# A change to a kernel

A Trainium2 kernel in raw Bass. Each change is traced through the code before it is run; then its result is given, and at the end why.

## The inputs

The reference program's inputs, by name, type and shape:

~~~text
x: float32 [3125, 64]
src: int32 [100000]
dst: int32 [100000]
edge_type_100: int32 [100000]
L0_gnn_W1: float32 [64, 64]
L0_gnn_b1: float32 [64]
L0_gnn_g1: float32 [64]
L0_gnn_be1: float32 [64]
L0_gnn_rm1: float32 [64]
L0_gnn_rv1: float32 [64]
L0_gnn_W2: float32 [64, 64]
L0_gnn_b2: float32 [64]
L0_gnn_g2: float32 [64]
L0_gnn_be2: float32 [64]
L0_gnn_rm2: float32 [64]
L0_gnn_rv2: float32 [64]
L1_gnn_W1: float32 [128, 128]
L1_gnn_b1: float32 [128]
L1_gnn_W2: float32 [128, 64]
L1_gnn_b2: float32 [64]
L2_gnn_init_rel: float32 [100, 64]
L2_gnn_c1_w_in: float32 [64, 128]
L2_gnn_c1_w_out: float32 [64, 128]
L2_gnn_c1_w_loop: float32 [64, 128]
L2_gnn_c1_w_rel: float32 [64, 128]
L2_gnn_c1_loop_rel: float32 [1, 64]
L2_gnn_c1_bias: float32 [128]
L2_gnn_c1_gamma: float32 [128]
L2_gnn_c1_beta: float32 [128]
L2_gnn_c2_w_in: float32 [128, 64]
L2_gnn_c2_w_out: float32 [128, 64]
L2_gnn_c2_w_loop: float32 [128, 64]
L2_gnn_c2_w_rel: float32 [128, 64]
L2_gnn_c2_loop_rel: float32 [1, 128]
L2_gnn_c2_bias: float32 [64]
L2_gnn_c2_gamma: float32 [64]
L2_gnn_c2_beta: float32 [64]
L3_gnn_W: float32 [64, 64]
L3_gnn_b: float32 [64]
L3_gnn_gamma: float32 [64]
L3_gnn_beta: float32 [64]
~~~

## The kernel

This version passes the check below. Parts that the changes do not touch are left out, as marked.

~~~python
from contextlib import ExitStack
import numpy as np
import concourse.bass as bass
from concourse import mybir
F32 = mybir.dt.float32
BF16 = mybir.dt.bfloat16
I32 = mybir.dt.int32
I16 = mybir.dt.int16
U16 = mybir.dt.uint16
ALU = mybir.AluOpType
ACT = mybir.ActivationFunctionType
AX = mybir.AxisListType
P = 128
NODES = 3125
BLOCKS = 25
LO = NODES // BLOCKS
D = 64
EDGES = 100000
HALF = EDGES // 2
HC = 392
COLS = 2 * HC
# ... lines 22 to 36 stand in the diff
RING4 = 4
QUADS = 98
NQ = 2 * QUADS
# ... lines 40 to 42 left out
WIN = 20
WC = WIN * BLOCKS
# ... lines 45 to 49 left out
SRC_RING = 6
BANKS_USED = 7
AT_ONCE = 28
# ... lines 53 to 57 left out
SEEN = NW * NQ
BLOCKS5 = 5
EVEN = LO // 16 * 16
# ... lines 61 to 67 stand in the diff
    im0 = im.copy()
    im[:, 0] = np.cos(np.pi * np.arange(d))
    fwd = np.concatenate([re, im], 1)
    neg = -re
    neg[:, 0] = im[:, 0]
    rel = np.concatenate([re, im0, neg], 1)
# ... lines 74 to 77 left out
def constants():
# ... lines 79 to 84 left out
    c[:, 3 * P + 3] = 1
    c[:, 3 * P + 8:3 * P + 8 + BLOCKS] = np.arange(BLOCKS)
# ... lines 87 to 93 stand in the diff
    return out
class Signal:
    def __init__(self, ctx, nc, name):
        self.sem = ctx.enter_context(nc.semaphore(name))
        self.base = 0
class Chain:
    def __init__(self, eng, signal):
        self.eng, self.of, self.n, self.turn = eng, signal, signal.base, 0
    def __call__(self, ins):
        self.n += 1
        ins.then_inc(self.of.sem, 1)
        self.eng.wait_ge(self.of.sem, self.n + self.turn)
# ... lines 106 to 108 left out
    def close(self):
        self.of.base = self.n
def gnn_stack(nc, a, out):
    ctx = ExitStack()
    with ctx:
        used = {}
        def sb(name, shape, dt, c=ctx):
            used[name] = used.get(name, 0) + 1
            if used[name] > 1:
                name = f"{name}_{used[name]}"
            return c.enter_context(nc.sbuf_tensor(name, shape, dt))
        def signal(name):
            return Signal(ctx, nc, name)
        psum = ctx.enter_context(nc.psum_tensor("psum", [P, 8 * BANK], F32))
        load = signal("load")
        store = signal("store")
        vec = signal("vec")
# ... lines 126 to 163 left out
        def together():
            return Stage(running[0]) if running else nc.Block()
# ... lines 166 to 168 left out
        left_d = nc.dram_tensor("adj_left", [LO, BLOCKS * PITCH], BF16, kind="Internal").ap()
        table_d = {d: nc.dram_tensor(f"gather_table{d}", [2 * NODES, d], F32, kind="Internal").ap()
# ... lines 171 to 176 stand in the diff
        quad_end = cst[:, 3 * P + 8 + BLOCKS:3 * P + 8 + BLOCKS + NQ]
        first_node = cst[:, 3 * P + 8 + BLOCKS + NQ:]
        deg_half = sb("deg_half", [LO, BUCKETS], F32)
        deg_in = sb("deg_in", [LO, BLOCKS], F32)
        ones_f = sb("ones_f", [P, P], F32)
# ... lines 182 to 190 left out
        rec = sb("rec", [P, COLS, 4], I16, records)
        row_i = sb("row_i", [P, COLS], I32, records)
# ... lines 193 to 197 left out
        def send_records(first, past):
            @running[0].gpsimd
            def _(pool):
                for c in range(first, past):
                    if c % HC == 0:
                        pool.wait_ge(ranked.sem, c // HC + 1)
                        pool.wait_ge(store.sem, store.base)
                    nc.gpsimd.indirect_dma_start(
                        rec_d[c // HC], bass.IndirectOffsetOnAxis(ap=row_i[:, c:c + 1], axis=0),
                        rec[:, c, :], None).then_inc(sent.sem, 16)
        sort = ExitStack()
        with sort:
            src_i = sb("src_i", [P, COLS], I32, sort)
            dst_i = sb("dst_i", [P, COLS], I32, sort)
            typ_i = sb("typ_i", [P, COLS], I32, sort)
            src_f = sb("src_f", [P, COLS], F32, sort)
            key = sb("key", [P, COLS], F32, sort)
            tmp = sb("tmp", [P, COLS], F32, sort)
            run = sb("run", [P, COLS], F32, sort)
            runs = sb("runs", [P, RUNS, HC], F32, sort)
            picked = sb("picked", [P, 2, BLOCKS, HC], F32, sort)
            sq_key = sb("sq_key", [P, RUNS, HC], F32, sort)
# ... lines 220 to 230 stand in the diff
                sb(n, [QUADS, 2, QE], F32, sort) for n in ("n_src", "n_dst", "n_row", "n_rem", "n_neg", "n_lo", "n_key"))
            n_row_i = sb("n_row_i", [QUADS, 2, QE], I32, sort)
            n_blk = sb("n_blk", [QUADS, 2, QE], F32, sort)
# ... lines 234 to 255 left out
            with together() as block:
                @block.sync
                def _(sp):
                    sp.dma_start(cst[:], a["const_small"]).then_inc(load.sem, 16)
# ... lines 260 to 269 left out
                    for t, name in ((nat_src_i, "src"), (nat_dst_i, "dst")):
                        for h in range(2):
# ... lines 272 to 274 left out
                            for rows in (slice(0, QUADS - 2), slice(QUADS - 2, QUADS - 1)):
                                sp.dma_start(t[rows, h, :], full[rows, :]).then_inc(load.sem, 16)
                            sp.dma_start(t[QUADS - 1:QUADS, h, 0:QLAST], rest).then_inc(load.sem, 16)
# ... lines 278 to 281 left out
                    sp.wait_ge(load.sem, load.base + 16 * n)
# ... lines 283 to 286 left out
            with together() as block:
                @block.vector
# ... lines 289 to 303 stand in the diff
                    for k in range(BLOCKS):
                        v.tensor_scalar(picked[:, 0, k, :], key[:, 0:HC], kvals[:, k:k + 1], 0.0, ALU.is_equal, ALU.add,
                                        accum_out=cnt[:, 0, k:k + 1]).then_inc(picked_in[0].sem, 1)
# ... lines 307 to 326 stand in the diff
                        bases(h)
                        dve.wait_ge(picked_in[h].sem, BLOCKS)
                        done = 2 * BLOCKS * h
                        def scan(k):
                            if k >= RUNS:
                                dve.wait_ge(ranking.sem, done + 2 * (k - RUNS) + 3)
                            v.tensor_tensor_scan(runs[:, k % RUNS, :], picked[:, h, k, :], src_f[:, at], base[:, h, k:k + 1],
                                                 ALU.add, ALU.bypass).then_inc(ranking.sem, 1)
# ... lines 335 to 350 left out
                        link(v.tensor_tensor_scan(run[:, at], mask[:, at], mask[:, at], 0.0, ALU.add, ALU.bypass))
                        link(v.scalar_tensor_tensor(mask[:, at], run[:, at], float(SLOTS - 1), mask[:, at], ALU.add, ALU.mult))
                        link(v.tensor_scalar(run[:, at], src_f[:, at], 0.0, None, ALU.is_ge))
# ... lines 354 to 359 stand in the diff
                    link(v.tensor_copy(n_row[:], n_row_i[:]))
                    link(v.scalar_tensor_tensor(n_rem[:], n_row[:], -float(LO), n_src[:], ALU.mult, ALU.add))
# ... lines 362 to 365 left out
                    dve.sem_inc(nat_made.sem, 1)
# ... lines 367 to 382 left out
                def _(pe):
                    for h in range(2):
                        bank = (6 + h) * BANK
# ... lines 386 to 404 left out
                def _(sp):
                    sp.wait_ge(store.sem, store.base)
# ... lines 407 to 441 left out
        block = Stage(running[0])
        @block.gpsimd
        def _(pool):
            nc.gpsimd.iota(iota16[:], pattern=[[1, WC]], base=0, channel_multiplier=0).then_inc(columns_made.sem, 1)
# ... lines 446 to 460 left out
            def _(act):
                nc.scalar.activation(as_f32[:, part_way:],
                                     one_col[0:LO, :].to_broadcast([LO, BLOCKS * PITCH // 2 - part_way]), ACT.Copy, scale=0.0)
# ... lines 464 to 763 left out
                    def _(dve):
                        if_wanted(dve, dve_part)
                    @block.tensor
                    def _(pe):
                        if_wanted(pe, pe_part)
                    @block.scalar
                    def _(act):
                        if_wanted(act, act_part)
                    @block.sync
                    def _(sp):
                        if_wanted(sp, sp_part)
# ... lines 775 to 786 left out
                def _(dve):
                    v = nc.vector
                    v.memset(ones_b[:], 1.0).then_inc(ones_made.sem, 1)
                    v.memset(share[:], 1.0 / QUARTER).then_inc(ones_made.sem, 1)
                    dve.wait_ge(nodes_turned.sem, 1)
                    link = Chain(dve, vec)
                    link(v.tensor_copy(deg_in[:], psum[0:LO, 0:BLOCKS]))
                    link.close()
# ... lines 795 to 833 left out
                def _(act):
                    for bank in range(BANKS):
                        at = slice(bank * BANK, min(bank * BANK + BANK, NODES))
                        act.wait_ge(summed.sem, bank + 1)
                        nc.scalar.copy(degree_rows[:, at], psum[:, at]).then_inc(act_step.sem, 1)
# ... lines 839 to 859 left out
        def dense(adj, parts12, parts3, ident_b, left, room, own, hidden, weights, post, act_post=None, finish=None, save=None, read=None):
            BANKS_IN = 2 if hidden else 4
# ... lines 862 to 1013 left out
                def _(dve):
                    link = Chain(dve, vec)
                    steps(nc.vector, link)
                    link.close()
# ... lines 1018 to 1020 left out
                def _(act):
                    link = Chain(act, act_step)
                    link(step())
                    link.close()
# ... lines 1025 to 1027 left out
                def _(sp):
                    for dst, src in pairs:
                        sp.dma_start(dst, src).then_inc(load.sem, 16)
                    sp.wait_ge(load.sem, load.base + 16 * len(pairs))
# ... lines 1032 to 1035 left out
                def _(sp):
                    for dst, src in pairs:
                        sp.dma_start(dst, src).then_inc(store.sem, 16)
                    sp.wait_ge(store.sem, store.base + 16 * len(pairs))
# ... lines 1040 to 1046 left out
                def _(act):
                    for v, root in zip(vectors, roots):
                        nc.scalar.activation(root[:], v, ACT.Sqrt).then_inc(act_step.sem, 1)
                @block.vector
                def _(dve):
                    link = Chain(dve, vec)
                    for n, (v, root) in enumerate(zip(vectors, roots)):
                        dve.wait_ge(act_step.sem, act_step.base + n + 1)
                        link(nc.vector.reciprocal(v, root[:]))
                    link.close()
# ... lines 1057 to 1084 left out
                        def _(pe):
                            nc.tensor.matmul(psum[0:LO, 0:m], ones_f[0:LO, 0:LO], part_sum[:],
                                             start=True, stop=True).then_inc(pe_step.sem, 1)
                        @block.vector
                        def _(dve):
                            dve.wait_ge(pe_step.sem, pe_step.base + 1)
                            link = Chain(dve, vec)
                            finish(nc.vector, link)
                            link.close()
# ... lines 1094 to 1217 left out
                def _(sp):
                    for dst, src in weights_in:
                        sp.dma_start(dst, src).then_inc(load.sem, 16)
                    sp.wait_ge(load.sem, load.base + 16 * len(weights_in))
# ... lines 1222 to 1233 left out
                def _(act):
                    act.wait_ge(lowered.sem, lowered.base + 1)
                    nc.scalar.activation(half_root[:], dinv_half[:], ACT.Sqrt).then_inc(act_step.sem, 1)
# ... lines 1237 to 1252 left out
            def _(sp):
                sp.wait_ge(kept_adj.sem, 32)
        adj_stack.close()
        RING, DEEP = 8, 16
        gathered = [signal(f"gathered{u}") for u in range(DEEP)]
        typed = [signal(f"typed{u}") for u in range(RING)]
        oh_t_made, oh_s_made = signal("oh_t_made"), signal("oh_s_made")
        rel_done, mult_done, prod_done = signal("rel_done"), signal("mult_done"), signal("prod_done")
        group_done, squared = signal("group_done"), signal("squared")
        AHEAD = 3
        BEHIND = 3
        MANY = 4
        def begin_gathers(d, gx):
            block = Stage(running[0])
            @block.gpsimd
            def _(pool):
                for g in range(GROUPS):
                    if g >= DEEP:
                        pool.wait_ge(mult_done.sem, g - DEEP + 1 + mult_done.base)
                    for k in range(GROUP):
# ... lines 1273 to 1276 left out
                        ).then_inc(gathered[g % DEEP].sem, 16)
        def edge_pass(d, acc, rel_parts, gx):
            W = 3 * d // 2
            RS = 2 * d
            RB = GROUP * RS
            RELS_KEPT = 4 * BANK // RB
            early = min(AHEAD, RELS_KEPT)
            with ExitStack() as c:
                tb = [sb(f"tb{u}", [P, GROUP * P], BF16, c) for u in range(RING)]
                oh_t = [sb(f"oh_t{u}", [P, GROUP * P], BF16, c) for u in range(AHEAD + 1)]
# ... lines 1287 to 1293 stand in the diff
                acc2 = acc.rearrange("p k f -> p (k f)")
# ... lines 1295 to 1301 stand in the diff
                                act.wait_ge(oh_s_made.sem, g + oh_s_made.base)
                            for k in range(GROUP):
                                t = g * GROUP + k
                                sq = nc.scalar.activation(sq_s[:, k, :], iota[:, 0:LO], ACT.Square,
                                                          bias=lo_s[:, t:t + 1], scale=-1.0)
                            sq.then_inc(squared.sem, 1)
                            act.wait_ge(squared.sem, g + 1 + squared.base)
                            nc.scalar.activation(oh_s[g % 4][:], sq_s[:], ACT.Relu, bias=one_col,
                                                 scale=-2.0).then_inc(oh_s_made.sem, 1)
                    @block.sync
                    def _(sp):
                        for g in range(GROUPS):
                            if g >= RING:
                                sp.wait_ge(oh_t_made.sem, g - RING + 1 + oh_t_made.base)
                            sp.dma_start(tb[g % RING][:], types[:, g * GROUP * P:(g + 1) * GROUP * P].to_broadcast([P, GROUP * P])
                                         ).then_inc(typed[g % RING].sem, 16)
                    @block.vector
                    def _(dve):
                        link = Chain(dve, vec)
                        v = nc.vector
                        def type_one_hot(g):
                            dve.wait_ge(typed[g % RING].sem, 16 * (g // RING + 1) + typed[g % RING].base)
                            v.tensor_scalar(oh_t[g % (AHEAD + 1)][:], tb[g % RING][:], part, None,
# ... lines 1325 to 1331 stand in the diff
                            for k in range(GROUP):
                                to = acc2[:, bass.ds(buckets[g % MANY * GROUP + k] * d, d)]
                                link(v.tensor_tensor(to, to, ps_out[g % (BEHIND + 1)][:, k * d:(k + 1) * d], ALU.add))
# ... lines 1335 to 1341 stand in the diff
                                else:
                                    dve.wait_ge(group_done.sem, g - early + 1 + group_done.base)
                                dve.wait_ge(gathered[g % DEEP].sem, 16 * GROUP * (g // DEEP + 1) + gathered[g % DEEP].base)
                                if g >= 1:
                                    dve.wait_ge(prod_done.sem, g + prod_done.base)
                                rel = ps_rel[g % RELS_KEPT].rearrange("p (g w) -> p g w", w=RS)
                                for s in range(2):
                                    mul = v.tensor_tensor(
                                        part_prod[:, :, s, :].rearrange("p g (a f) -> p g a f", a=2),
                                        gx[g % DEEP][:, :, s * d // 2:(s + 1) * d // 2].rearrange("p g (a f) -> p g a f", a=1).to_broadcast([P, GROUP, 2, d // 2]),
                                        rel[:, :, s * d // 2:s * d // 2 + d].rearrange("p g (a f) -> p g a f", a=2),
                                        ALU.mult)
                                mul.then_inc(mult_done.sem, 1)
# ... lines 1355 to 1361 stand in the diff
                                    buckets = load_buckets((g - BEHIND) * GROUP)
                                add_group(g - BEHIND, buckets)
                        link.close()
                    @block.tensor
                    def _(pe):
                        def relations(g):
                            pe.wait_ge(oh_t_made.sem, g + 1 + oh_t_made.base)
                            if g >= RELS_KEPT:
                                pe.wait_ge(mult_done.sem, g - RELS_KEPT + 1 + mult_done.base)
                            for k in range(GROUP):
                                for s in range(3):
                                    mm = nc.tensor.matmul(ps_rel[g % RELS_KEPT][:, k * RS:k * RS + W],
                                                          oh_t[g % (AHEAD + 1)][:, k * P:(k + 1) * P],
                                                          rel_parts[:, s, :], start=(s == 0), stop=(s == 2))
                            return mm
# ... lines 1377 to 1398 stand in the diff
                def _(pe):
                    for j, (to, lhs, rhs, turned_, first) in enumerate(jobs):
                        k, m = to.shape
                        where = psum[first:first + k, j * BANK:j * BANK + m]
                        mm = nc.tensor.transpose(where, lhs, rhs) if turned_ else \
                            nc.tensor.matmul(where, lhs, rhs, start=True, stop=True)
                        mm.then_inc(pe_step.sem, 1)
                @block.vector
                def _(dve):
                    link = Chain(dve, vec)
                    for j, (to, _, _, _, first) in enumerate(jobs):
                        k, m = to.shape
                        dve.wait_ge(pe_step.sem, pe_step.base + j + 1)
                        link(nc.vector.tensor_copy(to, psum[first:first + k, j * BANK:j * BANK + m]))
                    link.close()
# ... lines 1414 to 1418 left out
        def make_tables(n, d, feat, fwd, make_feat):
            with ExitStack() as c3:
                sc = [sb(f"scaled{n}_{hf}", [LO, BLOCKS, d], F32, c3) for hf in range(2)]
                if n == 1:
                    rec_s = sb("rec_s", [P, 2, HT, 4], I16, c3)
                    typ_f = sb("typ_f", [P, 2, HT], F32, c3)
                    typ_t = sb("typ_t", [CH, 2 * NCH, P], BF16, c3)
                with together() as block:
                    if n == 1:
                        @block.gpsimd
                        def _(pool):
                            pool.wait_ge(sent.sem, 16 * COLS)
                            for half in range(2):
                                pool.dma_start(rec_s[:, half, :, :].rearrange("p t w -> p (t w)"),
                                               rec_d[half][0:SLOTS, :].rearrange("(p t) w -> p (t w)", p=P)
                                               ).then_inc(records_in.sem, 16)
                    @block.tensor
                    def _(pe):
                        for c in range(CHUNKS + 1):
                            if n == 1 and c < CHUNKS:
# ... lines 1439 to 1441 left out
                                for j, b in enumerate(blocks):
                                    mm = nc.tensor.transpose(psum[0:d, c % 2 * BANK + j * LO:c % 2 * BANK + (j + 1) * LO],
                                                             x[:, b, :], ident[0:LO, 0:LO])
                                mm.then_inc(feats_turned.sem, 1)
                            if c >= 1:
# ... lines 1447 to 1451 left out
                                for j, b in enumerate(blocks):
                                    mm = nc.tensor.matmul(psum[0:LO, (4 + k % 4) * BANK + j * d:(4 + k % 4) * BANK + (j + 1) * d],
# ... lines 1454 to 1474 left out
                    def _(dve):
# ... lines 1476 to 1484 left out
                        if n == 1:
# ... lines 1486 to 1494 stand in the diff
                        for c in range(CHUNKS):
# ... lines 1496 to 1502 left out
                        if n == 1:
                            for half in range(2):
                                sp.wait_ge(typed_out.sem, (half + 1) * NCH)
                                sp.dma_start(typ_d[half * HT:(half + 1) * HT, :].rearrange("(c t) p -> t c p", t=CH),
                                             typ_t[:, half * NCH:(half + 1) * NCH, :]).then_inc(store.sem, 16)
                        sp.wait_ge(store.sem, store.base + 64 * CHUNKS + (32 if n == 1 else 0))
            for s in (feat_made, spectra_made):
# ... lines 1510 to 1519 stand in the diff
            cols = sb(f"columns{n}", [m, 3], F32, c)
# ... lines 1521 to 1525 left out
            with ExitStack() as c2:
# ... lines 1527 to 1539 left out
                load_all([(dftc[:], a[f"const_dft{d}"]), (wrel[:], a[pre + "w_rel"]),
                          (loop_col[:], a[pre + "loop_rel"].rearrange("a (k b) -> (a k) b", b=1))]
# ... lines 1542 to 1547 stand in the diff
                               + [(w_loop[:], inv, win[:, 2, :], False, 0)]
                               + [(wp[i * d:(i + 1) * d, 0, :] if T == 1 else wp[:, i, :], inv, win[:, i, :], False, i * d if T == 1 else 0)
# ... lines 1550 to 1564 left out
                    def _(dve):
                        link = Chain(dve, vec)
                        split_rel(nc.vector, link)
                        link.close()
                    @block.tensor
                    def _(pe):
                        for k in range(CHUNKS):
                            first, w, _ = chunk(k)
                            if k >= 4:
                                pe.wait_ge(loop_out.sem, k - 3 + loop_out.base)
                            nc.tensor.matmul(psum[0:m, k % 4 * BANK:k % 4 * BANK + w], whole_loop[:], feat[:, first:first + w],
                                             start=True, stop=True).then_inc(loop_done.sem, 1)
                    @block.scalar
                    def _(act):
                        for k in range(CHUNKS):
                            first, w, _ = chunk(k)
                            act.wait_ge(loop_done.sem, k + 1 + loop_done.base)
                            nc.scalar.activation(loop_t[:, first:first + w], psum[0:m, k % 4 * BANK:k % 4 * BANK + w],
                                                 ACT.Identity, bias=cols[:, 0:1], scale=1.0 / 3.0).then_inc(loop_out.sem, 1)
# ... lines 1584 to 1588 left out
            with ExitStack() as c2:
# ... lines 1590 to 1594 left out
                with together() as block:
# ... lines 1596 to 1626 left out
                    def _(pe):
                        for k in range(CHUNKS + 1):
                            if k < CHUNKS:
# ... lines 1630 to 1632 left out
                                for j in range(len(chunk(k)[2])):
                                    for t in range(T):
                                        to = (k % 2 * T + t) * BANK + j * LO
                                        mm = nc.tensor.transpose(psum[:, to:to + LO],
# ... lines 1637 to 1639 left out
                            if k >= 1:
# ... lines 1641 to 1645 left out
                                for t in range(T):
                                    mm = nc.tensor.matmul(psum[0:m, at:at + w], wp[:, t, :], turn[:, (k - 1) % 2, t, 0:w],
# ... lines 1648 to 1665 left out
        with ExitStack() as c:
# ... lines 1667 to 1672 left out
            sc_in = sb("l3_in", [LO, BLOCKS], F32, c)
            tables = ExitStack()
# ... lines 1675 to 1689 stand in the diff
                                                bias=norm1[:, 1:2], scale=norm1[:, 0:1])
                comp_layer(c2, 2, 2 * D, D, y1_t, fwd2[:], rel2[:], y2_t, norm2, None, bent)
# ... lines 1692 to 1713 left out
            with ExitStack() as c2:
# ... lines 1715 to 1719 left out
                with together() as block:
# ... lines 1721 to 1732 left out
                    def _(pe):
                        for k in range(CHUNKS):
                            pe.wait_ge(tanh_made.sem, k + 1)
                            for j, b in enumerate(chunk(k)[2]):
                                mm = nc.tensor.transpose(psum[0:LO, k * BANK + j * D:k * BANK + (j + 1) * D],
                                                         y2_t[:, b * LO:(b + 1) * LO], ident[0:D, 0:D])
                            mm.then_inc(turned_back.sem, 1)
# ... lines 1740 to 1770 left out
                def _(dve):
                    dve.wait_ge(again.sem, 16 * 5)
# ... lines 1773 to 1816 left out
~~~

## The check

Each version is built for the chip and then run in the instruction-level simulator with its race detector on. The run must end, and the outputs must be finite and agree with the reference within bounds. A version can fail by a data race, a semaphore race, a deadlock, NaN or inf, wrong values, a read of memory that it has not written, or a refusal by the build. The simulator fills memory that was never written with NaN and refuses most reads of bytes that still belong to an earlier tile. The race detector takes semaphore waits and drains, with what follows from them, as order. Queue order serves between TensorE's matmuls and transposes, except in the row-tile case below; on another engine it does not order a compute instruction's write after an earlier compute instruction's read, whatever the distance. It also counts as data races, when nothing orders them, two engines on one PSUM bank and 32-partition quadrant, reads included; two matmuls from different row tiles of one tiling mode into one bank and quadrant; and two Pool instructions in which different Q7 cores both read or both write the same 16 partitions, the cores being counted from each operand's start partition. A wait on an engine's compute instruction covers its earlier compute instructions. Most reads of SBUF or PSUM bytes last written under another tensor's name are refused, padding included.

## Change 1, to the kernel above

~~~diff
--- before.py
+++ after.py
@@ -22,15 +22,19 @@
 LAST = HALF - (P - 1) * HC
 UNUSED = P * HC - HALF
 BUCKETS = 2 * BLOCKS
-HT = 416
+HT = 392
 TILES = 2 * HT
 GROUP = 4
 GROUPS = TILES // GROUP
+HS = 416
+SPANS = 2 * HS
+SPAN_GROUPS = SPANS // GROUP
+KEPT = 64
 SLOTS = HT * P
 BANK = 512
 BANKS = -(-NODES // BANK)
 RELS = 100
-CH = 104
+CH = 98
 NCH = HT // CH
 EPS = 1e-5
 QUAD = 4
@@ -61,7 +65,8 @@
 ROWS = (slice(0, EVEN), slice(EVEN, LO))
 assert HT % GROUP == 0 and HT % CH == 0 and NQ % STEP == 0 and PAIRS % AT_ONCE == 0 and PAIRS % BATCH == 0 and QE // 2 < QLAST <= QE
 assert P < NW <= 2 * P and WC <= BANK
-assert HALF // P + BLOCKS <= HT and 0 < LAST <= HC
+assert HALF <= HT * P and -(-HALF // P) + BLOCKS <= HS and 0 < LAST <= HC and HS % GROUP == 0
+assert SPANS - TILES <= KEPT - 3 * GROUP
 def dft(d):
     n = np.arange(d)[:, None] * np.arange(d // 2)[None, :] * (2 * np.pi / d)
     re, im = np.cos(n), -np.sin(n)
@@ -87,7 +92,7 @@
     c[:, 3 * P + 8 + BLOCKS:3 * P + 8 + BLOCKS + NQ] = np.arange(NQ) + 1
     c[:, -2] = q * WIN
     c[:, -1] = (q + P) * WIN
-    out = {"const_small": c}
+    out = {"const_small": c, "const_spans": np.tile(np.arange(HS, dtype=np.float32), (P, 1))}
     for d in (64, 128):
         fwd, rel, inv = dft(d)
         out[f"const_dft{d}"] = np.concatenate([fwd, rel, inv, fwd.T], 1)
@@ -171,6 +176,7 @@
                    for d in (64, 128)}
         cst = sb("cst", [P, 3 * P + 8 + BLOCKS + NQ + 2], F32)
         ident, before = cst[:, 0:P], cst[:, P:2 * P]
+        kept_slots = cst[:, P:P + 2 * (BLOCKS + 1)].rearrange("p (h b) -> p h b", h=2)
         iota = cst[:, 2 * P:3 * P]
         part = cst[:, 3 * P + 2:3 * P + 3]
         kvals = cst[:, 3 * P + 8:3 * P + 8 + BLOCKS]
@@ -220,11 +226,9 @@
             rank = sb("rank", [P, COLS], F32, sort)
             mask = sb("mask", [P, COLS], F32, sort)
             cnt = sb("cnt", [P, 2, BLOCKS], F32, sort)
-            tot_i = sb("tot_i", [P, 2, BLOCKS], I32, sort)
-            nt = sb("nt", [P, 2, BLOCKS], F32, sort)
             base = sb("base", [P, 2, BLOCKS], F32, sort)
             empty = sb("empty", [P, HT, 4], I16, sort)
-            first_tile_f = sb("first_tile_f", [P, 2, BLOCKS], F32, sort)
+            slot_of = sb("slot_of", [P, 2, BLOCKS + 1], F32, sort)
             nat_src_i = sb("nat_src_i", [QUADS, 2, QE], I32, sort)
             nat_dst_i = sb("nat_dst_i", [QUADS, 2, QE], I32, sort)
             n_src, n_dst, n_row, n_rem, n_neg, n_lo, n_key = (
@@ -289,15 +293,14 @@
                 def _(dve):
                     link = Chain(dve, vec)
                     v = nc.vector
-                    def divide(n, lo, block):
+                    def divide(n, block):
                         link(v.tensor_scalar(row_i[:], n, 1.0 / LO, 0.004, ALU.mult, ALU.add))
                         link(v.tensor_copy(tmp[:], row_i[:]))
                         link(v.scalar_tensor_tensor(key[:], tmp[:], -float(LO), n, ALU.mult, ALU.add))
                         link(v.tensor_scalar(mask[:], key[:], 0.0, None, ALU.is_lt))
-                        link(v.scalar_tensor_tensor(lo, mask[:], float(LO), key[:], ALU.mult, ALU.add))
                         link(v.tensor_tensor(block, tmp[:], mask[:], ALU.subtract))
                     link(v.tensor_copy(src_f[:], src_i[:]))
-                    divide(src_f[:], rec[:, :, 0], run[:])
+                    divide(src_f[:], run[:])
                     link(v.tensor_scalar(mask[:], src_f[:], 0.0, None, ALU.is_lt))
                     link(v.scalar_tensor_tensor(key[:], mask[:], 100.0, run[:], ALU.mult, ALU.add))
                     dve.sem_inc(keys_made.sem, 1)
@@ -307,20 +310,18 @@
                     for h in range(2):
                         at = slice(h * HC, (h + 1) * HC)
                         link(v.tensor_scalar(rec[:, at, 1], dst_i[:, at], float(h * NODES), None, ALU.add))
-                        link(v.tensor_scalar(rec[:, at, 3], key[:, at], float(h * BLOCKS), None, ALU.add))
+                        link(v.memset(rec[:, at, 3], 0))
                     link(v.tensor_copy(rec[:, :, 2], typ_i[:]))
+                    link(v.tensor_copy(rec[:, :, 0], src_i[:]))
                     def bases(h):
                         bank = (6 + h) * BANK
                         dve.wait_ge(keys_summed[h].sem, 1)
-                        link(v.tensor_scalar(nt[:, h, :], psum[:, bank + BLOCKS:bank + 2 * BLOCKS], float(P - 1), None, ALU.add))
-                        link(v.tensor_copy(tot_i[:, h, :], nt[:, h, :]))
-                        link(v.tensor_scalar(tot_i[:, h, :], tot_i[:, h, :], 7, None, ALU.arith_shift_right))
-                        link(v.tensor_copy(nt[:, h, :], tot_i[:, h, :]))
-                        link(v.tensor_scalar(nt[:, h, :], nt[:, h, :], 1.0, None, ALU.max))
-                        link(v.tensor_tensor_scan(first_tile_f[:, h, :], nt[:, h, :], nt[:, h, :], 0.0, ALU.add, ALU.bypass))
-                        link(v.tensor_tensor(first_tile_f[:, h, :], first_tile_f[:, h, :], nt[:, h, :], ALU.subtract))
+                        totals = psum[:, bank + BLOCKS:bank + 2 * BLOCKS]
+                        link(v.memset(slot_of[:, h, 0:1], 0.0))
+                        link(v.tensor_copy(slot_of[:, h, 1:], totals))
+                        link(v.tensor_tensor_scan(slot_of[:, h, 1:], slot_of[:, h, 1:], slot_of[:, h, 1:], 0.0, ALU.add, ALU.bypass))
                         link(v.tensor_scalar(base[:, h, :], psum[:, bank:bank + BLOCKS], -1.0, None, ALU.add))
-                        link(v.scalar_tensor_tensor(base[:, h, :], first_tile_f[:, h, :], float(P), base[:, h, :], ALU.mult, ALU.add))
+                        link(v.tensor_tensor(base[:, h, :], base[:, h, :], slot_of[:, h, 0:BLOCKS], ALU.add))
                         dve.sem_inc(bases_made.sem, 1)
                     for h in range(2):
                         at = slice(h * HC, (h + 1) * HC)
@@ -354,6 +355,7 @@
                         link(v.tensor_tensor(tmp[:, at], tmp[:, at], run[:, at], ALU.mult))
                         link(v.tensor_tensor(row_i[:, at], tmp[:, at], mask[:, at], ALU.add))
                         dve.sem_inc(ranked.sem, 1)
+                    link(v.tensor_copy(kept_slots, slot_of[:]))
                     link(v.tensor_copy(n_src[:], nat_src_i[:]))
                     link(v.tensor_copy(n_dst[:], nat_dst_i[:]))
                     link(v.tensor_scalar(n_row_i[:], n_src[:], 1.0 / LO, 0.004, ALU.mult, ALU.add))
@@ -1287,7 +1289,8 @@
                 oh_s = [sb(f"oh_s{u}", [P, GROUP, LO], F32, c) for u in range(4)]
                 part_prod = sb("part_prod", [P, GROUP, 2, d], F32, c)
                 sq_s = sb("sq_s", [P, GROUP, LO], F32, c)
-                prod = [sb(f"prod{u}", [P, GROUP, d], F32, c) for u in range(BEHIND + 1)]
+                prod = sb("prod", [P, KEPT * d], F32, c)
+                by_tile = prod[:].rearrange("p (t f) -> p t f", f=d)
                 ps_rel = [psum[:, u * RB:(u + 1) * RB] for u in range(RELS_KEPT)]
                 ps_out = [psum[0:LO, (4 + u) * BANK:(4 + u) * BANK + GROUP * d] for u in range(BEHIND + 1)]
                 types = typ_d.rearrange("(a t) p -> a (t p)", a=1)
@@ -1295,7 +1298,7 @@
                 with together() as block:
                     @block.scalar
                     def _(act):
-                        for g in range(GROUPS):
+                        for g in range(SPAN_GROUPS):
                             if g >= 4:
                                 act.wait_ge(group_done.sem, g - 3 + group_done.base)
                             if g >= 1:
@@ -1325,7 +1328,7 @@
                                             ALU.is_equal).then_inc(oh_t_made.sem, 1)
                         regs = [dve.alloc_register(f"bucket{d}_{k}") for k in range(MANY * GROUP)]
                         def load_buckets(first):
-                            dve.load(regs, bucket_r[0:1, GROUP + first:GROUP + first + MANY * GROUP])
+                            dve.load(regs, bucket_r[0:1, first:first + MANY * GROUP])
                             return [dve.snap(r, min_val=0, max_val=BUCKETS - 1) for r in regs]
                         def add_group(g, buckets):
                             dve.wait_ge(group_done.sem, g + 1 + group_done.base)
@@ -1335,7 +1338,7 @@
                         link(v.memset(acc, 0.0))
                         for g in range(AHEAD):
                             type_one_hot(g)
-                        for g in range(GROUPS + BEHIND):
+                        for g in range(SPAN_GROUPS + BEHIND):
                             if g < GROUPS:
                                 if g < early:
                                     dve.wait_ge(rel_done.sem, 1 + rel_done.base)
@@ -1355,7 +1358,8 @@
                                 if g + AHEAD < GROUPS:
                                     type_one_hot(g + AHEAD)
                                 dve.wait_ge(mult_done.sem, g + 1 + mult_done.base)
-                                v.tensor_tensor(prod[g % (BEHIND + 1)][:], part_prod[:, :, 0, :], part_prod[:, :, 1, :],
+                                at = g * GROUP % KEPT
+                                v.tensor_tensor(by_tile[:, at:at + GROUP, :], part_prod[:, :, 0, :], part_prod[:, :, 1, :],
                                                 ALU.add).then_inc(prod_done.sem, 1)
                             if g >= BEHIND:
                                 if (g - BEHIND) % MANY == 0:
@@ -1377,22 +1381,32 @@
                         for g in range(early):
                             mm = relations(g)
                         mm.then_inc(rel_done.sem, 1)
-                        for g in range(GROUPS):
+                        regs = [[pe.alloc_register(f"tile{d}_{u}_{k}") for k in range(MANY * GROUP)] for u in range(2)]
+                        def load_tiles(g):
+                            of = regs[g // MANY % 2]
+                            pe.load(of, tile_r[0:1, g * GROUP:(g + MANY) * GROUP])
+                            return [pe.snap(r, min_val=0, max_val=KEPT - 1) for r in of]
+                        for g in range(SPAN_GROUPS):
+                            if g % MANY == 0:
+                                tiles = load_tiles(g)
                             if g + early < GROUPS:
                                 relations(g + early)
                             pe.wait_ge(oh_s_made.sem, g + 1 + oh_s_made.base)
-                            pe.wait_ge(prod_done.sem, g + 1 + prod_done.base)
+                            if g < GROUPS:
+                                pe.wait_ge(prod_done.sem, g + 1 + prod_done.base)
                             for k in range(GROUP):
                                 mm = nc.tensor.matmul(ps_out[g % (BEHIND + 1)][:, k * d:(k + 1) * d], oh_s[g % 4][:, k, :],
-                                                      prod[g % (BEHIND + 1)][:, k, :], start=True, stop=True)
+                                                      prod[:, bass.ds(tiles[g % MANY * GROUP + k] * d, d)], start=True, stop=True)
                             mm.then_inc(group_done.sem, 1)
-            for s in (mult_done, oh_t_made, oh_s_made, squared, prod_done, group_done):
+            for s in (mult_done, oh_t_made, prod_done):
                 s.base += GROUPS
+            for s in (oh_s_made, squared, group_done):
+                s.base += SPAN_GROUPS
             rel_done.base += 1
             for u in range(DEEP):
-                gathered[u].base += 16 * GROUP * (GROUPS // DEEP)
+                gathered[u].base += 16 * GROUP * len(range(u, GROUPS, DEEP))
             for u in range(RING):
-                typed[u].base += 16 * (GROUPS // RING)
+                typed[u].base += 16 * len(range(u, GROUPS, RING))
         def small_products(jobs):
             with together() as block:
                 @block.tensor
@@ -1486,9 +1500,8 @@
                             link = Chain(dve, vec)
                             dve.wait_ge(records_in.sem, 32)
                             v.tensor_copy(typ_f[:], rec_s[:, :, :, 2]).then_inc(types_cast.sem, 1)
-                            link(v.tensor_copy(lo_s[:, 0:TILES].rearrange("p (h t) -> p h t", h=2), rec_s[:, :, :, 0]))
                             link(v.tensor_copy(gidx_s[:, 0:TILES].rearrange("p (h t) -> p h t", h=2), rec_s[:, :, :, 1]))
-                            link(v.tensor_copy(bucket_r[:, GROUP:GROUP + TILES].rearrange("p (h t) -> p h t", h=2), rec_s[0:1, :, :, 3]))
+                            link(v.tensor_copy(src_s[:].rearrange("p (h t) -> p h t", h=2), rec_s[:, :, :, 0]))
                             link.close()
                     @block.sync
                     def _(sp):
@@ -1510,10 +1523,109 @@
                 s.base += CHUNKS
             scaled.base += 2 * CHUNKS
             store.base += 64 * CHUNKS + (32 if n == 1 else 0)
+        def make_spans(src_s, span_no, lo_s, bucket_r, tile_r):
+            B1 = BLOCKS + 1
+            with ExitStack() as c:
+                after = sb("span_after", [P, 2, B1], F32, c)
+                as_int = sb("span_as_int", [P, 2, B1], I32, c)
+                first = sb("span_first", [P, 2, B1], F32, c)
+                last = sb("span_last", [P, 2, BLOCKS], F32, c)
+                both = sb("span_both", [P, 2, 2, B1], F32, c)
+                diag = sb("span_diag", [B1, 4, B1], F32, c)
+                cols = sb("span_cols", [B1, 4], F32, c)
+                reached = sb("span_reached", [B1, 2, HS], BF16, c)
+                steps = sb("span_steps", [B1, 2, P], BF16, c)
+                ones = sb("span_ones", [B1, P], BF16, c)
+                tile_of = sb("span_tile", [P, 2, HS], F32, c)
+                less = sb("span_less", [P, 2, HS], F32, c)
+                select = sb("span_select", [CH, 2 * NCH, HS], F32, c)
+                src_t = sb("span_src_t", [CH, 2 * NCH, P], F32, c)
+                row = sb("span_row", [1, 2, HS], F32, c)
+                row_i = sb("span_row_i", [1, 2, HS], I32, c)
+                src_turned, src_kept, spans_reached, spans_counted, selects_made, spans_read = (
+                    signal(n) for n in ("src_turned", "src_kept", "spans_reached", "spans_counted", "selects_made", "spans_read"))
+                with together() as block:
+                    @block.tensor
+                    def _(pe):
+                        for h in range(2):
+                            for c_ in range(NCH):
+                                mm = nc.tensor.transpose(psum[0:CH, (6 + h) * BANK + c_ * P:(6 + h) * BANK + (c_ + 1) * P],
+                                                         src_s[:, h * HT + c_ * CH:h * HT + (c_ + 1) * CH], ident)
+                            mm.then_inc(src_turned.sem, 1)
+                        pe.wait_ge(spans_reached.sem, 1)
+                        for h in range(2):
+                            nc.tensor.matmul(psum[:, h * BANK:h * BANK + HS], steps[:, h, :], reached[:, h, :], start=True, stop=True)
+                            mm = nc.tensor.matmul(psum[:, (2 + h) * BANK:(2 + h) * BANK + HS], ones[:], reached[:, h, :],
+                                                  start=True, stop=True)
+                        mm.then_inc(spans_counted.sem, 1)
+                        pe.wait_ge(src_kept.sem, 2)
+                        for h in range(2):
+                            pe.wait_ge(selects_made.sem, h + 1)
+                            for c_ in range(NCH):
+                                mm = nc.tensor.matmul(psum[:, (4 + h) * BANK:(4 + h) * BANK + HS], src_t[:, h * NCH + c_, :],
+                                                      select[:, h * NCH + c_, :], start=(c_ == 0), stop=(c_ == NCH - 1))
+                            mm.then_inc(spans_read.sem, 1)
+                    @block.scalar
+                    def _(act):
+                        for h in range(2):
+                            act.wait_ge(src_turned.sem, h + 1)
+                            nc.scalar.copy(src_t[:, h * NCH:(h + 1) * NCH, :],
+                                           psum[0:CH, (6 + h) * BANK:(6 + h) * BANK + NCH * P].rearrange("p (c m) -> p c m", c=NCH)
+                                           ).then_inc(src_kept.sem, 1)
+                    @block.vector
+                    def _(dve):
+                        link = Chain(dve, vec)
+                        v = nc.vector
+                        def floor_tile(to, of):
+                            n = as_int[:, :, 0:of.shape[2]]
+                            link(v.tensor_copy(n, of))
+                            link(v.tensor_scalar(n, n, 7, None, ALU.arith_shift_right))
+                            link(v.tensor_copy(to, n))
+                        starts = both[:, 0, :, :]
+                        floor_tile(first[:], kept_slots)
+                        link(v.tensor_scalar(after[:], kept_slots, -1.0, None, ALU.add))
+                        floor_tile(last[:], after[:, :, 1:])
+                        link(v.tensor_tensor(last[:], last[:], first[:, :, 0:BLOCKS], ALU.subtract))
+                        link(v.tensor_scalar(last[:], last[:], 1.0, None, ALU.add))
+                        link(v.memset(starts[:, :, 0:1], 0.0))
+                        for h in range(2):
+                            link(v.tensor_tensor_scan(both[:, 0, h, 1:], last[:, h, :], last[:, h, :], 0.0, ALU.add, ALU.bypass))
+                        link(v.tensor_tensor(first[:], starts, first[:], ALU.subtract))
+                        link(v.tensor_copy(both[:, 1, :, 0:1], first[:, :, 0:1]))
+                        link(v.tensor_tensor(both[:, 1, :, 1:], first[:, :, 1:], first[:, :, 0:BLOCKS], ALU.subtract))
+                        link(v.tensor_tensor(diag[:], both[0:B1, :, :, :].rearrange("p q h b -> p (q h) b"),
+                                             ident[0:B1, 0:B1].rearrange("p (a b) -> p a b", a=1).to_broadcast([B1, 4, B1]), ALU.mult))
+                        link(v.tensor_reduce(cols[:], diag[:], AX.X, ALU.add))
+                        link(v.memset(ones[:], 1.0))
+                        for h in range(2):
+                            link(v.tensor_scalar(reached[:, h, :], span_no[0:B1, :], cols[:, h:h + 1], None, ALU.is_ge))
+                            link(v.tensor_scalar(steps[:, h, :], ones_f[0:B1, :], cols[:, 2 + h:3 + h], None, ALU.mult))
+                        dve.sem_inc(spans_reached.sem, 1)
+                        dve.wait_ge(spans_counted.sem, 1)
+                        for h in range(2):
+                            link(v.tensor_tensor(tile_of[:, h, :], span_no[:], psum[:, h * BANK:h * BANK + HS], ALU.subtract))
+                            for c_ in range(NCH):
+                                link(v.tensor_scalar(select[:, h * NCH + c_, :], tile_of[0:CH, h, :], float(-CH * c_), part[0:CH, :],
+                                                     ALU.add, ALU.is_equal))
+                            dve.sem_inc(selects_made.sem, 1)
+                        for h in range(2):
+                            reaches = psum[:, (2 + h) * BANK:(2 + h) * BANK + HS]
+                            link(v.tensor_scalar(less[:, h, :], reaches, float(-LO), float(LO), ALU.mult, ALU.add))
+                            link(v.tensor_scalar(row[:, h, :], reaches[0:1, :], -1.0, float(BLOCKS - 1), ALU.add, ALU.min))
+                            link(v.tensor_scalar(bucket_r[:, h * HS:(h + 1) * HS], row[:, h, :], float(h * BLOCKS), None, ALU.add))
+                            link(v.tensor_scalar(row[:, h, :], tile_of[0:1, h, :], float(h * HT), float(TILES - 1), ALU.add, ALU.min))
+                        link(v.tensor_copy(row_i[:], row[:]))
+                        link(v.tensor_scalar(row_i[:], row_i[:], KEPT - 1, None, ALU.bitwise_and))
+                        link(v.tensor_copy(tile_r[:].rearrange("p (h t) -> p h t", h=2), row_i[:]))
+                        for h in range(2):
+                            dve.wait_ge(spans_read.sem, h + 1)
+                            link(v.tensor_tensor(lo_s[:, h * HS:(h + 1) * HS], psum[:, (4 + h) * BANK:(4 + h) * BANK + HS],
+                                                 less[:, h, :], ALU.add))
+                        link.close()
         loop_done, loop_out = signal("loop_done"), signal("loop_out")
         end_scaled, end_turned, end_copied, end_done, end_out, counted = (
             signal(n) for n in ("end_scaled", "end_turned", "end_copied", "end_done", "end_out", "chunk_counted"))
-        def comp_layer(c, n, d, m, feat, fwd, rel_in, y_t, norm, rel_next, make_feat, also=[]):
+        def comp_layer(c, n, d, m, feat, fwd, rel_in, y_t, norm, rel_next, make_feat, also=[], loaded=None):
             half, W, T = d // 2, 3 * d // 2, 2 * d // P
             pre = f"L2_gnn_c{n}_"
             wp = sb(f"wp{n}", [P, T, m], F32, c)
@@ -1542,6 +1654,8 @@
                          + [(win[:, i, :], a[pre + w]) for i, w in enumerate(("w_in", "w_out", "w_loop"))]
                          + [(cols[:, i:i + 1], a[pre + w].rearrange("(k b) -> k b", b=1)) for i, w in enumerate(("bias", "gamma", "beta"))]
                          + also)
+                if loaded is not None:
+                    loaded()
                 relm, inv, fwd_t = dftc[:, d:d + W], dftc[:, d + W:2 * d + W], dftc[:, 2 * d + W:]
                 small_products([(rel_t[:], rel_in, ident[0:RELS, 0:RELS], True, 0)]
                                + [(loop_f[:, s:s + 1], relm[:, s * half:s * half + d], loop_col[:], False, 0) for s in range(2)]
@@ -1675,15 +1789,19 @@
             rel = sb("rel", [RELS, D], F32, tables)
             rel2 = sb("rel2", [RELS, 2 * D], F32, tables)
             fwd2 = sb("fwd2", [2 * D, 2 * D], F32, tables)
-            lo_s = sb("lo_s", [P, TILES + GROUP], F32, tables)
+            lo_s = sb("lo_s", [P, SPANS], F32, tables)
             gidx_s = sb("gidx_s", [P, TILES + 2 * GROUP], I32, tables)
-            bucket_r = sb("bucket_r", [1, GROUP + TILES], I16, tables)
+            bucket_r = sb("bucket_r", [1, SPANS], U16, tables)
+            tile_r = sb("tile_r", [1, SPANS], U16, tables)
             with ExitStack() as c2:
                 x_t = sb("x_turned", [D, NODES], F32, c2)
+                src_s = sb("src_s", [P, TILES], F32, c2)
+                span_no = sb("span_no", [P, HS], F32, c2)
                 def turned_nodes(first, w, turned):
                     return nc.scalar.copy(x_t[:, first:first + w], turned)
                 comp_layer(c2, 1, D, 2 * D, x_t[:], fwd1[:], rel[:], y1_t, norm1, rel2[:], turned_nodes,
-                           [(rel[:], a["L2_gnn_init_rel"]), (fwd2[:], a["const_dft128"][:, 0:2 * D])])
+                           [(rel[:], a["L2_gnn_init_rel"]), (fwd2[:], a["const_dft128"][:, 0:2 * D]),
+                            (span_no[:], a["const_spans"])], lambda: make_spans(src_s, span_no, lo_s, bucket_r, tile_r))
             with ExitStack() as c2:
                 def bent(first, w, _):
                     return nc.scalar.activation(y1_t[:, first:first + w], y1_t[:, first:first + w], ACT.Tanh,
~~~

### Trace

1. Hunks in order.
   - HT 416→392, CH 104→98 (NCH 4); new HS=416, SPANS=832, SPAN_GROUPS=208, KEPT=64. GROUPS becomes 784/4=196.
   - Asserts are replaced, and the constant `const_spans` [128, 416] is added.
   - `kept_slots` is a view of 52 columns inside `before` in `cst`.
   - Sort stage: `nt`, `tot_i`, `first_tile_f` go and `slot_of` comes. `divide` loses `lo`; `rec` field 0 is now the source and field 3 is 0.
   - `bases` packs the buckets by slot instead of by tile. `kept_slots` is written after the ranking loop.
   - `edge_pass`: `prod` is one ring of 64 tiles, the ScalarE, add and output-matmul loops run 208 groups, `load_buckets` loses its offset, and TensorE loads tile registers and waits on `prod_done` only when `g < GROUPS`. The bases are split.
   - `make_tables` fills `src_s`; the new `make_spans` fills `lo_s`, `bucket_r`, `tile_r`; `comp_layer` calls it through `loaded`; the tables are resized.

2. Constants. 392·128=50176≥50000; ceil(50000/128)+25=391+25=416≤416; 832−784=48≤64−12=52. 392%4=0 and 392%98=0. NCH·P=512 fp32 fills exactly one bank for the transposes. The asserts hold.

3. `kept_slots` over `before`: can the write meet a TensorE read of `before`? VectorE has waited on `keys_summed[h]` for both halves by then, and a wait on an engine's compute instruction covers its earlier compute instructions. Whether later left-out lines read `before` cannot be seen, so nothing is rested on it.

4. `bases`: `slot_of[:, h, 0]` is 0 and columns 1..25 are an inclusive scan of the totals, so `slot_of[0:25]` are the starts. `base` adds the start to prefix−1. Each op goes through `link`, so same-engine dependencies are awaited. The scan runs in place over equal patterns, which is elementwise.

5. `make_spans` arithmetic. `first` = start>>7 and `last` = (end−1)>>7; the span count is last−first+1, at least 0 (an empty aligned bucket gives 0). `starts` has 26 entries, the first 0, so `reaches`≥1 and `reaches−1` capped at 24 is a legal bucket. Past the end `reaches` is 26, so lo = src−3125 < 0, no one-hot column matches, and the output is zero. `reached` is 0/1, and `steps` holds small integer differences, exact in BF16.

6. `make_spans` order. TensorE transposes into banks 6 and 7, and ScalarE copies each after `src_turned` h+1. The counts go to banks 0–3, read by VectorE after `spans_counted`. Selected sources go to banks 4 and 5 after `src_kept` 2 and `selects_made` h+1, each read after `spans_read` h+1. No bank has two engines at once. `src_s` is written in `make_tables` under its own name, and the call site of that function is left out; `span_no` comes with `load_all`, which waits for its loads before `loaded()`.

7. Does the ring of 64 lose a tile? At group g VectorE writes tiles 4g..4g+3 and replaces 4g−64..4g−61. Its previous iteration ran `add_group(g-4)`, which waited for `group_done` g−3, so span groups up to g−4 are finished. A later span s≥4(g−3) reads a tile of at least s−48 = 4g−60. That is beyond the replaced ones. A lag of 49 is possible only at index 831 (tail), where no writes remain. Upward, tile≤span, and `prod_done` g+1 has written it. The ring holds.

8. Registers and loops. `load_buckets` reaches 816+16=832, the end of `bucket_r`; `load_tiles` ends at 204·4+16=832. TensorE allocates 32 registers per pass; the Trainium skill does not give a register count. The gather and type bases count `len(range(u, GROUPS, ...))`, which suits 196 groups: slots 0–3 of 16 get 13 uses and the others 12.

9. Removed order: what did `pe.wait_ge(prod_done.sem, g + 1 ...)` guard besides `prod`? Output matmuls write `ps_out[g % 4]`, bank 4+g%4. That bank was last read by VectorE in `add_group(g-4)`, inside VectorE iteration g−1. The product of group g is issued in iteration g, after that linked add, so `prod_done` ≥ g+1 also says that the bank has been read out. Trips: at g=4, `prod_done` 5 follows `add_group(0)`; at g=195, `prod_done` 196 follows `add_group(191)`, which read bank 7. Both are ordered.

10. Now g=196, the first trip without the wait. TensorE writes `ps_out[0]`, bank 4, last written by group 192 and read by `add_group(192)`. That add runs in VectorE iteration 195, after the product that raised `prod_done` to 196. Could another wait cover it?
    - `relations(g + early)` is not called at g=196 (196+3 and 196+2 are not below 196), so its `mult_done` wait is absent.
    - `oh_s_made` 197 comes from ScalarE, whose waits are `group_done` 193, `oh_s_made` 196 and `squared` 197: from TensorE and ScalarE only.
    - `load_tiles(196)` waits on no semaphore.
    - `add_group(192)` increments `vec` through `link`, and nothing in the TensorE or ScalarE loop waits on `vec`.

    So `group_done` 193 releases both the VectorE read of bank 4 and, through ScalarE, the TensorE write into it, with no order between those two.

11. The rest of the tail, 197..207, is the same: group 197 writes bank 5 against `add_group(193)`, and so on. ScalarE waits for `group_done` g−3, which is TensorE's own progress, so TensorE can run through all the tail groups without VectorE. Partitions 0..124 are the same on both sides, so every quadrant is shared. The Trainium skill states that a TensorE write and a VectorE read on one bank and quadrant at once raise a collision, and that PSUM must be guarded by semaphores. No such guard is left here.

12. Deadlock: ScalarE at g waits for `group_done` g−3, TensorE at g for `oh_s_made` g+1, VectorE for `group_done` of finished groups. The waits point backwards, so the loop would end.

13. Weighing: the unguarded reuse of `ps_out` banks for groups 196–207 exists on every schedule, in both passes, since no wait chain links the add to the write. A detector that goes by waits should report it first at d=64. Wrong values would only follow if TensorE really got ahead. The register count and the unseen users of `before` stay smaller risks. The forecast is a data race on PSUM.

Verdict before the run: it fails with a data race (chance of passing: 6 in 100).

### Result

The version failed with a data race.

~~~text
PsumBankConflict: PSUM bank conflict (core 0): PE WRITE(psum) and the earlier DVE READ(psum) both use PSUM bank 4, partitions 0-31, and nothing orders them: the earlier instruction is DVE instruction #3260 and engine PE is only synchronized with DVE instructions through #3257.
Prior Instruction I-34969 : DVE TensorTensor out=[dt.float32@acc1_set:R[DVE_tmp_34974][[3200, 125], [1, 64]]] in=[dt.float32@acc1_set:R[DVE_tmp_34974][[3200, 125], [1, 64]], dt.float32@psum_set+2176:[[4096, 125], [1, 64]]] op=AluOpType.add  update:S[vec]++1
Current Instruction I-45858 :  PE Matmult out=[dt.float32@psum_set+2048:[[4096, 125], [1, 64]]] in=[dt.float32@prod_set:R[PE_tmp_45856][[4096, 128], [1, 64]], dt.float32@oh_s0_set:[[500, 128], [1, 125]]] start_tensor_calc=True stop_tensor_calc=True tile_size=(128, 128) tile_position=(0, 0) 
~~~

## Trying a fix

Step 10 found it: the Matmult to `psum_set+2048` is `ps_out[0]` at d=64, and DVE #3260 reads `+2176`, k=2 of `add_group(192)`. PE stops at #3257, the last product. `prod_done` must keep counting through 207, which mends both passes.

~~~diff
--- before.py
+++ after.py
@@ -1362,4 +1362,6 @@
                                 v.tensor_tensor(by_tile[:, at:at + GROUP, :], part_prod[:, :, 0, :], part_prod[:, :, 1, :],
                                                 ALU.add).then_inc(prod_done.sem, 1)
+                            elif g < SPAN_GROUPS:
+                                dve.sem_inc(prod_done.sem, 1)
                             if g >= BEHIND:
                                 if (g - BEHIND) % MANY == 0:
@@ -1393,13 +1395,12 @@
                                 relations(g + early)
                             pe.wait_ge(oh_s_made.sem, g + 1 + oh_s_made.base)
-                            if g < GROUPS:
-                                pe.wait_ge(prod_done.sem, g + 1 + prod_done.base)
+                            pe.wait_ge(prod_done.sem, g + 1 + prod_done.base)
                             for k in range(GROUP):
                                 mm = nc.tensor.matmul(ps_out[g % (BEHIND + 1)][:, k * d:(k + 1) * d], oh_s[g % 4][:, k, :],
                                                       prod[:, bass.ds(tiles[g % MANY * GROUP + k] * d, d)], start=True, stop=True)
                             mm.then_inc(group_done.sem, 1)
-            for s in (mult_done, oh_t_made, prod_done):
+            for s in (mult_done, oh_t_made):
                 s.base += GROUPS
-            for s in (oh_s_made, squared, group_done):
+            for s in (oh_s_made, squared, prod_done, group_done):
                 s.base += SPAN_GROUPS
             rel_done.base += 1
~~~

At g=196 VectorE raises `prod_done` to 197 only after the linked, awaited `add_group(192)`; g=207 likewise follows `add_group(203)`. That orders each bank's reads before its next write. No cycle arises, since `add_group(g-4)` needs only `group_done` g-3. Each pass makes 208 increments, matching the new base step. The remaining risk is a fault in the d=128 pass or in the final values that the early stop hid; it is modest. Chance of passing: 85 in 100.

The patched version passed the check.

The run confirms that the linked adds, followed by `sem_inc`, free the `ps_out` bank; the patched version was not run on a chip. The patch cures the fault and keeps the change whole; TensorE gives up only rewriting a `ps_out` bank in the tail before its last adds are done. The message does not name `add_group(192)` or "the last product"; both are likely readings. "`prod_done` must keep counting" is too strong: another semaphore raised after those adds would also serve.

## Why change 1 failed

A PSUM bank and quadrant that one engine reads may be rewritten by another engine only after that read is ordered before the write, by whatever wait or drain stands for that reader. In the old kernel the `prod_done` wait of each group from 4 on also freed the bank, because VectorE issues a product only after earlier adds that `link` has awaited. Putting that wait under `if g < GROUPS:` dropped this protection along with the need for a product.

A chip would be exposed too: the Trainium skill's PSUM page says a TensorE write and a VectorE read on one bank and quadrant at the same time collide, and nothing in the failing version stops an overwrite before the add. Not run on a chip.

The trace in hindsight. Step 10 decided it, prepared by step 9, which saw that the `prod_done` wait also guarded the bank. Recounts of the ring distance (4g−60 against 4g−61), the register loads ending at 832 and the 13 and 12 slot uses agree with the code. The patched version passes with the 64-tile ring, the 32 TensorE registers per pass and `kept_slots` over `before` unchanged, so those doubts close for the check. Step 3 left open whether later left-out lines read `before`, and step 6 the call site of `make_tables`, which lies in left-out lines. Step 13's order of d=64 first fits `acc1` in the message.

To carry over. When a wait is removed or made conditional, as here for the trips past the producer's count, list every buffer which that wait also protected, PSUM banks awaiting readout included, and check that some other order covers each one that is still reused where the wait is gone.
